# A change to a kernel

A Trainium2 kernel in raw Bass. Each change is traced through the code before it is run; then its result is given, and at the end why.

## The inputs

From the reference program:

~~~python
kernel_name = 'mk_rec_standalone_d1_rec_r8_857b22'
~~~

The reference program's inputs, by name, type and shape:

~~~text
r_x: int32 [1024, 100]
L0_rec_W1: float32 [256, 5000]
L0_rec_b1: float32 [256]
L0_rec_W2: float32 [625, 256]
L0_rec_b2: float32 [625]
~~~

## The kernel

This version passes the check below.

~~~python
import concourse.bass as bass
import concourse.mybir as mybir
from contextlib import ExitStack
BATCH, IDS, N_IDS, D, CLASSES = 1024, 100, 5000, 256, 625
P = 128
LO = 128
LO_BITS = 7
HI = -(-N_IDS // LO)
TILE = 128
TILES = BATCH // TILE
BANK = 512
D_HALVES = D // P
CUT = min(CLASSES, BANK)
HOT_ROWS = 32
HOT_SLOTS = 4
HOT_STEPS = TILE // HOT_ROWS
COUNT_ROWS = 16
COUNT_SLOTS = 2
COUNT_STEPS = TILE // COUNT_ROWS
ROWS_PER_BANK = COUNT_ROWS // 2
CHUNKS = 8
CHUNK_HI = HI // CHUNKS
STAGES = 3
HI_CUTS = [0, 4, 8, 13, 18, 23, 28, 34, 40]
assert HOT_STEPS == HOT_SLOTS and HI_CUTS[-1] == HI and len(HI_CUTS) == COUNT_STEPS + 1
assert CHUNK_HI * CHUNKS == HI and ROWS_PER_BANK * HI <= BANK
def recommender(nc, ids, w1, b1, w2, b2, out):
    f32, f32r, bf16, i32 = mybir.dt.float32, mybir.dt.float32r, mybir.dt.bfloat16, mybir.dt.int32
    ALU, ACT = mybir.AluOpType, mybir.ActivationFunctionType
    with ExitStack() as ctx:
        def sb(name, shape, dt):
            return ctx.enter_context(nc.sbuf_tensor(name, shape, dt))
        def sem(name):
            return ctx.enter_context(nc.semaphore(name))
        ids_i = sb("ids_i", [IDS, BATCH], i32)
        lows_i = sb("lows_i", [IDS, BATCH], i32)
        wrap = lows_i[:, :].bitcast(f32)
        lows = sb("lows", [IDS, BATCH, 2], bf16)
        highs = sb("highs", [IDS, BATCH, 2], bf16)
        digit = sb("digit", [P, LO], bf16)
        hot = sb("hot", [IDS, HOT_SLOTS, HOT_ROWS, LO + HI], bf16)
        bits = sb("bits", [P, 2, HI, TILE], f32r)
        w_stage = sb("w_stage", [P, STAGES, CHUNK_HI, D], f32)
        w_parts = sb("w_parts", [P, HI, 2, D], f32r)
        w2_s = sb("w2_s", [P, D_HALVES, CLASSES], f32)
        b1_s = sb("b1_s", [P, D_HALVES], f32)
        b2_s = sb("b2_s", [P, CLASSES], f32)
        ident = sb("ident", [P, P], f32)
        h_high = sb("h_high", [TILE, D], f32)
        h = sb("h", [TILE, D], f32)
        hT = sb("hT", [P, D_HALVES, TILE], f32)
        y = sb("y", [TILE, CLASSES], f32)
        counts = ctx.enter_context(nc.psum_tensor("counts", [P, COUNT_SLOTS, 2, BANK], f32))
        acc = ctx.enter_context(nc.psum_tensor("acc", [TILE, 2, BANK], f32))
        fin = ctx.enter_context(nc.psum_tensor("fin", [P, 2 * BANK], f32))
        hT_psum = fin[:, BANK + 128:BANK + 128 + D].rearrange("p (c b) -> p c b", c=D_HALVES)
        ids_landed = [sem(f"ids_landed{n}") for n in range(2)]
        small_landed = sem("small_landed")
        w_landed = [sem(f"w_landed{s}") for s in range(STAGES)]
        const_made = sem("const_made")
        vec_chain = sem("vec_chain")
        digits_int = sem("digits_int")
        digits_ready = sem("digits_ready")
        w_high_ready = sem("w_high_ready")
        w_ready = sem("w_ready")
        hot_ready = sem("hot_ready")
        counted = sem("counted")
        bits_ready = sem("bits_ready")
        acc_ready = sem("acc_ready")
        h_high_ready = sem("h_high_ready")
        h_ready = sem("h_ready")
        hT_in_psum = sem("hT_in_psum")
        hT_ready = sem("hT_ready")
        fin_ready = sem("fin_ready")
        y_ready = sem("y_ready")
        y_stored = sem("y_stored")
        pieces = [(0, TILE), (TILE, BATCH)]
        def turns(eng, first, last, turn, **how):
            with eng.Fori(0, (last - first + 1) // 2) as pair:
                turn(pair * 2 + first, 1, **how)
                turn(pair * 2 + first + 1, 0, **how)
        block = ctx.enter_context(nc.Block())
        @block.sync
        def _(sp):
            for n, (lo, hi) in enumerate(pieces):
                sp.dma_start(ids_i[:, lo:hi], ids[:, lo:hi]).then_inc(ids_landed[n], 16)
            for c in range(CHUNKS):
                if c >= STAGES:
                    sp.wait_ge(w_ready, c - STAGES + 1)
                sp.dma_start(w_stage[:, c % STAGES], w1[:, c * CHUNK_HI:(c + 1) * CHUNK_HI, :])\
                    .then_inc(w_landed[c % STAGES], 16)
            with sp.Fori(0, TILES) as t:
                sp.wait_ge(y_ready, t + 1)
                sp.dma_start(out[bass.ds(t * TILE, TILE), :], y[:, :]).then_inc(y_stored, 16)
            sp.wait_ge(y_stored, 16 * TILES)
        @block.gpsimd
        def _(pool):
            nc.gpsimd.iota(digit[:, :], pattern=[[1, LO]], base=0, channel_multiplier=0,
                           allow_small_or_imprecise_dtypes=True).then_inc(const_made, 1)
            nc.gpsimd.memset(ident[:, :], 0.0).then_inc(const_made, 1)
            pool.wait_ge(const_made, 2)
            nc.gpsimd.affine_select(out=ident[:, :], in_=ident[:, :], compare_op=ALU.not_equal, fill=1.0,
                                    base=0, pattern=[[-1, P]], channel_multiplier=1).then_inc(const_made, 1)
        @block.vector
        def _(dve):
            def cut(piece):
                lo, hi = pieces[piece]
                x, low = ids_i[:, lo:hi], lows_i[:, lo:hi]
                dve.wait_ge(ids_landed[piece], 16)
                nc.vector.tensor_scalar(wrap[:, lo:hi], x, 0.0, float(N_IDS + 1), ALU.is_lt, ALU.mult)\
                    .then_inc(vec_chain, 1)
                dve.wait_ge(vec_chain, 3 * piece + 1)
                nc.vector.tensor_tensor(x, x, wrap[:, lo:hi], ALU.add).then_inc(vec_chain, 1)
                dve.wait_ge(vec_chain, 3 * piece + 2)
                nc.vector.tensor_scalar(low, x, LO - 1, None, ALU.bitwise_and).then_inc(vec_chain, 1)
                dve.wait_ge(vec_chain, 3 * piece + 3)
                nc.vector.tensor_scalar(x, x, LO_BITS, None, ALU.arith_shift_right).then_inc(digits_int, 1)
            def one_hot(t, step):
                rows = bass.ds(t * TILE + step * HOT_ROWS, HOT_ROWS)
                for digits, at, n in ((lows, 0, LO), (highs, LO, HI)):
                    last = nc.vector.tensor_tensor(
                        hot[:, step, :, at:at + n].rearrange("m b (v w) -> m b v w", w=2),
                        digits[:, rows, :].unsqueeze(2).broadcast_to([IDS, HOT_ROWS, n // 2, 2]),
                        digit[0:IDS, 0:n].rearrange("m (v w) -> m v w", w=2).unsqueeze(1)
                        .broadcast_to([IDS, HOT_ROWS, n // 2, 2]), ALU.is_equal)
                last.then_inc(hot_ready, 1)
            def one_hot_again(t, step):
                dve.wait_ge(counted, (t - 1) * COUNT_STEPS + (step + 1) * (COUNT_STEPS // HOT_STEPS))
                one_hot(t, step)
            def split_low(c):
                ks = slice(c * CHUNK_HI, (c + 1) * CHUNK_HI)
                dve.wait_ge(w_high_ready, c + 1)
                nc.vector.tensor_tensor(w_parts[:, ks, 1, :], w_stage[:, c % STAGES],
                                        w_parts[:, ks, 0, :].bitcast(f32), ALU.subtract).then_inc(w_ready, 1)
            def add_halves(t, half, first):
                dve.wait_ge(h_high_ready, t + 1)
                if not first:
                    dve.wait_ge(hT_in_psum, t)
                nc.vector.tensor_tensor(h[:, :], acc[:, half, D:2 * D], h_high[:, :], ALU.add)\
                    .then_inc(h_ready, 1)
            def finish(t, first):
                dve.wait_ge(fin_ready, t + 1)
                if not first:
                    dve.wait_ge(y_stored, t * 16)
                nc.vector.tensor_tensor(y[:, :], fin[:, 0:CLASSES], b2_s[:, :], ALU.add)\
                    .then_inc(y_ready, 1)
            def turn(t, half, hots=True, first=False):
                for step in range(HOT_STEPS):
                    if hots:
                        one_hot_again(t + 2, step)
                    if step == 1:
                        add_halves(t, half, first)
                finish(t, first)
            cut(0)
            dve.wait_ge(const_made, 1)
            dve.wait_ge(digits_ready, 1)
            for step in range(HOT_STEPS - 1):
                one_hot(0, step)
            cut(1)
            one_hot(0, HOT_STEPS - 1)
            dve.wait_ge(digits_ready, 2)
            for step in range(HOT_STEPS):
                split_low(2 * step)
                split_low(2 * step + 1)
                one_hot_again(1, step)
            dve.wait_ge(digits_ready, TILES)
            dve.wait_ge(small_landed, 3 * 16)
            turn(0, 0, first=True)
            turns(dve, 1, TILES - 4, turn)
            turn(TILES - 3, 1)
            turn(TILES - 2, 0, hots=False)
            turn(TILES - 1, 1, hots=False)
        @block.scalar
        def _(act):
            act.dma_start(w2_s[:, :, :], w2).then_inc(small_landed, 16)
            act.dma_start(b1_s[:, :], b1).then_inc(small_landed, 16)
            act.dma_start(b2_s[:, :], b2.broadcast_to([P, CLASSES])).then_inc(small_landed, 16)
            def widen(t):
                lo, hi = t * TILE, (t + 1) * TILE
                act.wait_ge(digits_int, 1 if hi <= pieces[0][1] else 2)
                for src, dst in ((lows_i, lows), (ids_i, highs)):
                    last = nc.scalar.activation(
                        dst[:, lo:hi, :], src[:, lo:hi].unsqueeze(2).broadcast_to([IDS, hi - lo, 2]), ACT.Copy)
                last.then_inc(digits_ready, 1)
            def split_high(c):
                act.wait_ge(w_landed[c % STAGES], 16 * (c // STAGES + 1))
                nc.scalar.activation(w_parts[:, c * CHUNK_HI:(c + 1) * CHUNK_HI, 0, :], w_stage[:, c % STAGES],
                                     ACT.Copy).then_inc(w_high_ready, 1)
            def to_bits(t, half, step, fresh=False):
                rows = bits[:, half, :, step * COUNT_ROWS:(step + 1) * COUNT_ROWS]
                act.wait_ge(counted, t * COUNT_STEPS + step + 1)
                if step == 0 and not fresh:
                    act.wait_ge(acc_ready, t - 1)
                nc.scalar.activation(
                    rows.rearrange("p k (x b) -> p x b k", x=2),
                    counts[:, step % COUNT_SLOTS, :, 0:ROWS_PER_BANK * HI]
                    .rearrange("p x (b k) -> p x b k", k=HI), ACT.Sign).then_inc(bits_ready, 1)
            def take_high(t, half, first):
                act.wait_ge(acc_ready, t + 1)
                if not first:
                    act.wait_ge(h_ready, t)
                nc.scalar.activation(h_high[:, :], acc[:, half, 0:D], ACT.Copy).then_inc(h_high_ready, 1)
            def take_hT(t, first):
                act.wait_ge(hT_in_psum, t + 1)
                if not first:
                    act.wait_ge(fin_ready, t)
                for c in range(D_HALVES):
                    last = nc.scalar.activation(hT[:, c, :], hT_psum[:, c, :], ACT.Identity, bias=b1_s[:, c:c + 1])
                last.then_inc(hT_ready, 1)
            def turn(t, half, bits_too=True, first=False):
                take_high(t, half, first)
                for step in range(COUNT_STEPS):
                    if bits_too:
                        to_bits(t + 2, half, step)
                    if step == 1:
                        take_hT(t, first)
            widen(0)
            for step in range(COUNT_STEPS):
                if step % 2 == 0 and step // 2 < STAGES:
                    split_high(step // 2)
                if step == COUNT_STEPS - 4:
                    widen(1)
                to_bits(0, 0, step, fresh=True)
            split_high(3)
            for step in range(COUNT_STEPS):
                if step < CHUNKS - 4:
                    split_high(step + 4)
                to_bits(1, 1, step, fresh=True)
                if step + 2 < TILES:
                    widen(step + 2)
            act.wait_ge(small_landed, 3 * 16)
            turn(0, 0, first=True)
            turns(act, 1, TILES - 4, turn)
            turn(TILES - 3, 1)
            turn(TILES - 2, 0, bits_too=False)
            turn(TILES - 1, 1, bits_too=False)
        @block.tensor
        def _(pe):
            def count(t, step, first=False):
                if step % (HOT_ROWS // COUNT_ROWS) == 0:
                    pe.wait_ge(hot_ready, t * HOT_STEPS + step // (HOT_ROWS // COUNT_ROWS) + 1)
                if not (first and step < COUNT_SLOTS):
                    pe.wait_ge(bits_ready, t * COUNT_STEPS + step - COUNT_SLOTS + 1)
                for r in range(COUNT_ROWS):
                    row = step * COUNT_ROWS + r
                    digits = hot[:, row // HOT_ROWS, row % HOT_ROWS, :]
                    at = (r % ROWS_PER_BANK) * HI
                    last = nc.tensor.matmul(counts[:, step % COUNT_SLOTS, r // ROWS_PER_BANK, at:at + HI],
                                            digits[:, 0:LO], digits[:, LO:LO + HI], start=True, stop=True)
                last.then_inc(counted, 1)
            def first_layer(t, half, step, first=False, fresh=False):
                if step == 0:
                    pe.wait_ge(bits_ready, (t + 1) * COUNT_STEPS)
                    if not fresh:
                        pe.wait_ge(h_ready, t - 1)
                for k in range(HI_CUTS[step], HI_CUTS[step + 1]):
                    if first and k % CHUNK_HI == 0:
                        pe.wait_ge(w_ready, k // CHUNK_HI + 1)
                    last = nc.tensor.matmul(acc[:, half, :], bits[:, half, k, :],
                                            w_parts[:, k].rearrange("p x d -> p (x d)"),
                                            start=(k == 0), stop=(k == HI - 1))
                if step == COUNT_STEPS - 1:
                    last.then_inc(acc_ready, 1)
            def transpose_h(t):
                pe.wait_ge(h_ready, t + 1)
                for c in range(D_HALVES):
                    last = nc.tensor.transpose(hT_psum[:, c, :], h[:, c * P:(c + 1) * P], ident[:, :])
                last.then_inc(hT_in_psum, 1)
            def second_layer(t, first=False):
                pe.wait_ge(hT_ready, t + 1)
                if not first:
                    pe.wait_ge(y_ready, t)
                for lo, hi in ((0, CUT), (CUT, CLASSES)):
                    for c in range(D_HALVES):
                        last = nc.tensor.matmul(fin[:, lo:hi], hT[:, c, :], w2_s[:, c, lo:hi],
                                                start=(c == 0), stop=(c == D_HALVES - 1))
                last.then_inc(fin_ready, 1)
            def turn(t, half, count_too=True, first=False):
                for step in range(COUNT_STEPS):
                    if count_too:
                        count(t + 2, step)
                    first_layer(t + 1, 1 - half, step, fresh=first)
                    if step == 1:
                        transpose_h(t)
                    if step == 3:
                        second_layer(t, first)
            for step in range(COUNT_STEPS):
                count(0, step, first=True)
            for step in range(COUNT_STEPS):
                first_layer(0, 0, step, first=True, fresh=True)
                if step % 2 == 1:
                    count(1, step - 1)
                    count(1, step)
            pe.wait_ge(const_made, 3)
            pe.wait_ge(small_landed, 3 * 16)
            turn(0, 0, first=True)
            turns(pe, 1, TILES - 4, turn)
            turn(TILES - 3, 1)
            turn(TILES - 2, 0, count_too=False)
            transpose_h(TILES - 1)
            second_layer(TILES - 1)
def kernel(r_x, L0_rec_W1, L0_rec_b1, L0_rec_W2, L0_rec_b2):
    import numpy as np
    import concourse.bacc as bacc
    from concourse.bass_utils import run_bass_kernel_spmd
    w1 = np.zeros((HI * LO, D), np.float32)
    w1[:N_IDS] = np.asarray(L0_rec_W1).T
    arrays = {
        "ids": np.ascontiguousarray(np.asarray(r_x).T),
        "w1": np.ascontiguousarray(w1.reshape(HI, LO, D).transpose(1, 0, 2)),
        "b1": np.ascontiguousarray(np.asarray(L0_rec_b1).reshape(D_HALVES, P).T),
        "w2": np.ascontiguousarray(np.asarray(L0_rec_W2).T.reshape(D_HALVES, P, CLASSES).transpose(1, 0, 2)),
        "b2": np.ascontiguousarray(np.asarray(L0_rec_b2).reshape(1, CLASSES)),
    }
    nc = bacc.Bacc("TRN2", target_bir_lowering=False, num_devices=1)
    drams = [nc.dram_tensor(name, a.shape, mybir.dt.from_np(a.dtype), kind="ExternalInput").ap()
             for name, a in arrays.items()]
    out = nc.dram_tensor("out", (BATCH, CLASSES), mybir.dt.float32, kind="ExternalOutput").ap()
    recommender(nc, *drams, out)
    return run_bass_kernel_spmd(nc, [arrays], core_ids=[0]).results[0]["out"]
~~~

## The check

Each version is built for the chip and then run in the instruction-level simulator with its race detector on. The run must end, and the outputs must be finite and agree with the reference within bounds. A version can fail by a data race, a semaphore race, a deadlock, NaN or inf, wrong values, a read of memory that it has not written, or a refusal by the build. The simulator fills memory that was never written with NaN and refuses most reads of bytes that still belong to an earlier tile.

## Change 1, to the kernel above

~~~diff
--- before.py
+++ after.py
@@ -18,12 +18,13 @@
 COUNT_SLOTS = 2
 COUNT_STEPS = TILE // COUNT_ROWS
 ROWS_PER_BANK = COUNT_ROWS // 2
-CHUNKS = 8
+CHUNKS = 10
 CHUNK_HI = HI // CHUNKS
+PE_CHUNKS = 6
 STAGES = 3
 HI_CUTS = [0, 4, 8, 13, 18, 23, 28, 34, 40]
 assert HOT_STEPS == HOT_SLOTS and HI_CUTS[-1] == HI and len(HI_CUTS) == COUNT_STEPS + 1
-assert CHUNK_HI * CHUNKS == HI and ROWS_PER_BANK * HI <= BANK
+assert CHUNK_HI * CHUNKS == HI and CHUNK_HI * D == 2 * BANK and ROWS_PER_BANK * HI <= BANK
 def recommender(nc, ids, w1, b1, w2, b2, out):
     f32, f32r, bf16, i32 = mybir.dt.float32, mybir.dt.float32r, mybir.dt.bfloat16, mybir.dt.int32
     ALU, ACT = mybir.AluOpType, mybir.ActivationFunctionType
@@ -46,15 +47,17 @@
         b1_s = sb("b1_s", [P, D_HALVES], f32)
         b2_s = sb("b2_s", [P, CLASSES], f32)
         ident = sb("ident", [P, P], f32)
+        neg_ident = sb("neg_ident", [P, P], f32r)
         h_high = sb("h_high", [TILE, D], f32)
         h = sb("h", [TILE, D], f32)
         hT = sb("hT", [P, D_HALVES, TILE], f32)
         y = sb("y", [TILE, CLASSES], f32)
         counts = ctx.enter_context(nc.psum_tensor("counts", [P, COUNT_SLOTS, 2, BANK], f32))
-        acc = ctx.enter_context(nc.psum_tensor("acc", [TILE, 2, BANK], f32))
+        acc = ctx.enter_context(nc.psum_tensor("acc", [TILE, 2 * BANK], f32))
         fin = ctx.enter_context(nc.psum_tensor("fin", [P, 2 * BANK], f32))
+        diffs = [acc, fin]
         hT_psum = fin[:, BANK + 128:BANK + 128 + D].rearrange("p (c b) -> p c b", c=D_HALVES)
-        ids_landed = [sem(f"ids_landed{n}") for n in range(2)]
+        ids_landed = [sem(f"ids_landed{n}") for n in range(3)]
         small_landed = sem("small_landed")
         w_landed = [sem(f"w_landed{s}") for s in range(STAGES)]
         const_made = sem("const_made")
@@ -62,7 +65,10 @@
         digits_int = sem("digits_int")
         digits_ready = sem("digits_ready")
         w_high_ready = sem("w_high_ready")
-        w_ready = sem("w_ready")
+        neg_ident_ready = sem("neg_ident_ready")
+        w_diff = sem("w_diff")
+        w_low_pe = sem("w_low_pe")
+        w_low_dve = sem("w_low_dve")
         hot_ready = sem("hot_ready")
         counted = sem("counted")
         bits_ready = sem("bits_ready")
@@ -74,7 +80,7 @@
         fin_ready = sem("fin_ready")
         y_ready = sem("y_ready")
         y_stored = sem("y_stored")
-        pieces = [(0, TILE), (TILE, BATCH)]
+        pieces = [(0, TILE), (TILE, 2 * TILE), (2 * TILE, BATCH)]
         def turns(eng, first, last, turn, **how):
             with eng.Fori(0, (last - first + 1) // 2) as pair:
                 turn(pair * 2 + first, 1, **how)
@@ -86,7 +92,11 @@
                 sp.dma_start(ids_i[:, lo:hi], ids[:, lo:hi]).then_inc(ids_landed[n], 16)
             for c in range(CHUNKS):
                 if c >= STAGES:
-                    sp.wait_ge(w_ready, c - STAGES + 1)
+                    before = c - STAGES
+                    if before < PE_CHUNKS:
+                        sp.wait_ge(w_diff, before + 1)
+                    else:
+                        sp.wait_ge(w_low_dve, before - PE_CHUNKS + 1)
                 sp.dma_start(w_stage[:, c % STAGES], w1[:, c * CHUNK_HI:(c + 1) * CHUNK_HI, :])\
                     .then_inc(w_landed[c % STAGES], 16)
             with sp.Fori(0, TILES) as t:
@@ -131,12 +141,13 @@
                 ks = slice(c * CHUNK_HI, (c + 1) * CHUNK_HI)
                 dve.wait_ge(w_high_ready, c + 1)
                 nc.vector.tensor_tensor(w_parts[:, ks, 1, :], w_stage[:, c % STAGES],
-                                        w_parts[:, ks, 0, :].bitcast(f32), ALU.subtract).then_inc(w_ready, 1)
+                                        w_parts[:, ks, 0, :].bitcast(f32), ALU.subtract)\
+                    .then_inc(w_low_dve, 1)
             def add_halves(t, half, first):
                 dve.wait_ge(h_high_ready, t + 1)
                 if not first:
                     dve.wait_ge(hT_in_psum, t)
-                nc.vector.tensor_tensor(h[:, :], acc[:, half, D:2 * D], h_high[:, :], ALU.add)\
+                nc.vector.tensor_tensor(h[:, :], acc[:, half * BANK + D:half * BANK + 2 * D], h_high[:, :], ALU.add)\
                     .then_inc(h_ready, 1)
             def finish(t, first):
                 dve.wait_ge(fin_ready, t + 1)
@@ -160,8 +171,10 @@
             one_hot(0, HOT_STEPS - 1)
             dve.wait_ge(digits_ready, 2)
             for step in range(HOT_STEPS):
-                split_low(2 * step)
-                split_low(2 * step + 1)
+                if PE_CHUNKS + step < CHUNKS:
+                    split_low(PE_CHUNKS + step)
+                if step == HOT_STEPS - 1:
+                    cut(2)
                 one_hot_again(1, step)
             dve.wait_ge(digits_ready, TILES)
             dve.wait_ge(small_landed, 3 * 16)
@@ -177,7 +190,7 @@
             act.dma_start(b2_s[:, :], b2.broadcast_to([P, CLASSES])).then_inc(small_landed, 16)
             def widen(t):
                 lo, hi = t * TILE, (t + 1) * TILE
-                act.wait_ge(digits_int, 1 if hi <= pieces[0][1] else 2)
+                act.wait_ge(digits_int, 1 + [hi <= end for _, end in pieces].index(True))
                 for src, dst in ((lows_i, lows), (ids_i, highs)):
                     last = nc.scalar.activation(
                         dst[:, lo:hi, :], src[:, lo:hi].unsqueeze(2).broadcast_to([IDS, hi - lo, 2]), ACT.Copy)
@@ -186,6 +199,11 @@
                 act.wait_ge(w_landed[c % STAGES], 16 * (c // STAGES + 1))
                 nc.scalar.activation(w_parts[:, c * CHUNK_HI:(c + 1) * CHUNK_HI, 0, :], w_stage[:, c % STAGES],
                                      ACT.Copy).then_inc(w_high_ready, 1)
+            def take_low(c):
+                act.wait_ge(w_diff, c + 1)
+                nc.scalar.activation(w_parts[:, c * CHUNK_HI:(c + 1) * CHUNK_HI, 1, :],
+                                     diffs[c % 2][:, :].rearrange("p (k d) -> p k d", d=D), ACT.Copy)\
+                    .then_inc(w_low_pe, 1)
             def to_bits(t, half, step, fresh=False):
                 rows = bits[:, half, :, step * COUNT_ROWS:(step + 1) * COUNT_ROWS]
                 act.wait_ge(counted, t * COUNT_STEPS + step + 1)
@@ -199,7 +217,7 @@
                 act.wait_ge(acc_ready, t + 1)
                 if not first:
                     act.wait_ge(h_ready, t)
-                nc.scalar.activation(h_high[:, :], acc[:, half, 0:D], ACT.Copy).then_inc(h_high_ready, 1)
+                nc.scalar.activation(h_high[:, :], acc[:, half * BANK:half * BANK + D], ACT.Copy).then_inc(h_high_ready, 1)
             def take_hT(t, first):
                 act.wait_ge(hT_in_psum, t + 1)
                 if not first:
@@ -214,17 +232,25 @@
                         to_bits(t + 2, half, step)
                     if step == 1:
                         take_hT(t, first)
+            act.wait_ge(const_made, 3)
+            nc.scalar.activation(neg_ident[:, :], ident[:, :], ACT.Copy, scale=-1.0).then_inc(neg_ident_ready, 1)
             widen(0)
+            split_high(0)
+            split_high(1)
+            take_low(0)
+            split_high(2)
+            for n in range(COUNT_STEPS // 2):
+                to_bits(0, 0, 2 * n, fresh=True)
+                to_bits(0, 0, 2 * n + 1, fresh=True)
+                take_low(n + 1)
+                split_high(n + 3)
+                if n == 2:
+                    widen(1)
+            take_low(5)
+            split_high(7)
             for step in range(COUNT_STEPS):
-                if step % 2 == 0 and step // 2 < STAGES:
-                    split_high(step // 2)
-                if step == COUNT_STEPS - 4:
-                    widen(1)
-                to_bits(0, 0, step, fresh=True)
-            split_high(3)
-            for step in range(COUNT_STEPS):
-                if step < CHUNKS - 4:
-                    split_high(step + 4)
+                if step + 8 < CHUNKS:
+                    split_high(step + 8)
                 to_bits(1, 1, step, fresh=True)
                 if step + 2 < TILES:
                     widen(step + 2)
@@ -255,8 +281,12 @@
                         pe.wait_ge(h_ready, t - 1)
                 for k in range(HI_CUTS[step], HI_CUTS[step + 1]):
                     if first and k % CHUNK_HI == 0:
-                        pe.wait_ge(w_ready, k // CHUNK_HI + 1)
-                    last = nc.tensor.matmul(acc[:, half, :], bits[:, half, k, :],
+                        c = k // CHUNK_HI
+                        if c < PE_CHUNKS:
+                            pe.wait_ge(w_low_pe, PE_CHUNKS)
+                        else:
+                            pe.wait_ge(w_low_dve, c - PE_CHUNKS + 1)
+                    last = nc.tensor.matmul(acc[:, half * BANK:(half + 1) * BANK], bits[:, half, k, :],
                                             w_parts[:, k].rearrange("p x d -> p (x d)"),
                                             start=(k == 0), stop=(k == HI - 1))
                 if step == COUNT_STEPS - 1:
@@ -284,14 +314,32 @@
                         transpose_h(t)
                     if step == 3:
                         second_layer(t, first)
-            for step in range(COUNT_STEPS):
-                count(0, step, first=True)
+            def subtract_high(c):
+                pe.wait_ge(w_high_ready, c + 1)
+                if c >= 2:
+                    pe.wait_ge(w_low_pe, c - 1)
+                per_bank = CHUNK_HI // 2
+                for bank in range(2):
+                    ks = slice(bank * per_bank, (bank + 1) * per_bank)
+                    to = diffs[c % 2][:, bank * BANK:(bank + 1) * BANK]
+                    nc.tensor.matmul(to, ident[:, :], w_stage[:, c % STAGES, ks].rearrange("p k d -> p (k d)"),
+                                     start=True, stop=False)
+                    last = nc.tensor.matmul(to, neg_ident[:, :], w_parts[:, c * CHUNK_HI:(c + 1) * CHUNK_HI, 0, :]
+                                            [:, ks, :], start=False, stop=True)
+                last.then_inc(w_diff, 1)
+            pe.wait_ge(const_made, 3)
+            pe.wait_ge(neg_ident_ready, 1)
+            subtract_high(0)
+            subtract_high(1)
+            for n in range(COUNT_STEPS // 2):
+                count(0, 2 * n, first=True)
+                count(0, 2 * n + 1, first=True)
+                subtract_high(n + 2)
             for step in range(COUNT_STEPS):
                 first_layer(0, 0, step, first=True, fresh=True)
                 if step % 2 == 1:
                     count(1, step - 1)
                     count(1, step)
-            pe.wait_ge(const_made, 3)
             pe.wait_ge(small_landed, 3 * 16)
             turn(0, 0, first=True)
             turns(pe, 1, TILES - 4, turn)
~~~

### Trace

1. Hunks in order.
- Constants: `CHUNKS` 8→10, so `CHUNK_HI` 5→4; `PE_CHUNKS = 6`; a new assert.
- Buffers: `neg_ident` (f32r) added; `acc` becomes flat `[TILE, 2 * BANK]`; `diffs = [acc, fin]`; three `ids_landed`.
- Semaphores: `w_ready` splits into `w_low_pe` and `w_low_dve`; `w_diff` and `neg_ident_ready` are new.
- `pieces` now has three ranges.
- SP: the `w_stage` refill waits on `w_diff` or `w_low_dve`.
- DVE: `split_low` covers chunks 6..9 only; `cut(2)` sits in the tile 1 loop.
- ACT: `widen` index, `take_low`, flat `acc` slices, new prologue order.
- PE: `first_layer` waits, `subtract_high`, new prologue; the `const_made` wait moves earlier.

2. Sizes. 4·10 = 40 = `HI`, and 4·256 = 1024 = 2·512, so the asserts hold. `w_stage` shrinks from 3·5·256·4 = 15360 to 12288 bytes per partition, while `neg_ident` adds 512. PSUM is counts 4 banks + acc 2 + fin 2 = 8, unchanged. Space closes.

3. Operands of `subtract_high`. Each output is one bank, 512 fp32. The first matmul is fp32 by fp32 with `start=True`; the second is f32r by f32r with `start=False`. Both write the same columns of one bank, so the second accumulates onto set bits, as the Trainium skill's PSUM page describes. The second's moving operand is `[128, 2, 256]`, 512 elements, against a flat 512-column output; element counts agree. The arithmetic is stage minus high, which is the low part. `neg_ident` is written by ACT from `ident` after `const_made` 3, and PE waits `neg_ident_ready` 1. No unwritten bytes are read.

4. PSUM reuse by `diffs`. Chunk 2 writes `acc` again: `if c >= 2: pe.wait_ge(w_low_pe, c - 1)` gives 1, which is `take_low(0)`. Chunk 5 waits 4, which is `take_low(3)`, the last reader of `fin`. `first_layer(0, ...)` waits `w_low_pe` 6 before its first matmul into `acc`, so both `acc` and `fin` are drained by then. Closed by `pe.wait_ge(w_low_pe, PE_CHUNKS)`.

5. `w_stage` reuse. Chunk 3 overwrites slot 0 after `w_diff` 1; PE reached that through `w_high_ready` 1, so both readers are done. Chunk 8 takes slot 2 after `w_diff` 6 (chunk 5). Chunk 9 takes slot 0 after `w_low_dve` 1, meaning `split_low(6)` has read chunk 6. The landing counts are 16, 32, 48, and 64 for chunk 9. Each next DMA on a semaphore follows the previous one's full count. No semaphore race here.

6. Prologue of tile 0. ACT order: high 0, high 1, low 0, high 2; then for n = 0..3 two `to_bits`, `take_low(n+1)`, `split_high(n+3)`; then `take_low(5)`, `split_high(7)`. PE order: subtract 0, 1; then two counts and `subtract_high(n + 2)`.
- n=0: `subtract_high(2)` needs `w_high_ready` 3 and `w_low_pe` 1, both issued before `to_bits`. `take_low(1)` needs `w_diff` 2, already met.
- n=1: `subtract_high(3)` needs high 3, issued after `take_low(1)`. Met.
- n=3: `subtract_high(5)` needs `w_high_ready` 6 and `w_low_pe` 4, both from n=2 on ACT.
- `take_low(5)` needs `w_diff` 6 from that call. `widen(1)` waits `digits_int` 2, from `cut(1)`, which needs `ids_landed[1]`.
This stretch runs through. At its end `w_high_ready` can be 8, for chunks 0..7.

7. Is the third piece of digits produced before ACT blocks on it? ACT then enters the tile 1 loop. Step 0: `if step + 8 < CHUNKS` gives 8 < 10, so `split_high(8)` brings `w_high_ready` to 9. Next is `to_bits(1, 1, 0, fresh=True)`, waiting `counted` 9. Then `widen(2)`: lo = 256, hi = 384, and the piece ends are 128, 256, 1024, so the index is 2 and the wait is `digits_int` 3. The third increment comes only from `cut(2)`.

8. DVE reaches `cut(2)` as follows. Step 0: `split_low(6)` needs `w_high_ready` 7, then one-hot for `counted` 2. Step 1: `split_low(7)` needs 8. Step 2: `split_low(8)` needs 9. All are met. Step 3 first runs `split_low(PE_CHUNKS + step)`, because 9 < 10, and its line is `dve.wait_ge(w_high_ready, c + 1)`, value 10. Only after that call comes `if step == HOT_STEPS - 1: cut(2)`.

9. Who supplies the tenth `w_high_ready`? Only `split_high(9)`, issued by ACT at step 1 of the tile 1 loop, behind `widen(2)` of step 0. The calls before `widen(2)` are chunks 0..8, nine increments. ACT thus holds at `digits_int` ≥ 3 while the value is 2; DVE holds at `w_high_ready` ≥ 10 while the value is 9. Each increment sits behind the other engine's wait in that engine's own stream. The Trainium skill's PSUM page calls the ScalarE and VectorE queues strict FIFO, so neither can be overtaken.

10. Could another engine free this? PE can issue `first_layer` for tile 0 up to chunk 8 (`w_low_dve` 3) at the most, and its counts for tile 1 stop earlier on `bits_ready`: `count(1, 3)` needs 8 + 3 - 2 + 1 = 10, while ACT has signalled only 9. SP can deliver chunk 9 once `w_low_dve` is 1, but landing it increments `w_landed[0]`, not `w_high_ready`. Neither missing value has another source.

11. Remaining places. The flat slices `half * BANK + D` address the same bytes as before. `vec_chain` waits for piece 2 are 7, 8, 9, consistent with three increments per cut. No earlier race shows among the accesses traced.

12. Weighing. The cycle ACT `widen(2)` → DVE `cut(2)` → DVE `split_low(9)` → ACT `split_high(9)` holds whatever the timing. The only lesser doubt is the builder's view of the mixed-rank matmul operand, whose sizes agree. The forecast is a run that stops with ACT and DVE waiting on each other, before any output row is stored.

Verdict before the run: it deadlocks (chance of passing: 3 in 100).

### Result

The version deadlocked.

~~~text
DeadlockException: Deadlock detected!
simulate(): machine quiescent with 59 timeline(s) still parked — deadlock:
  core 0 I-143: parked on SemWait { wait: SyncWait { sync_type: semaphore, id: 111, ant_name: Some("w_high_ready"), wait_mode: sem_ge_imm, wait_value: Some(10), wait_reg: None }, receive_overhead_ns: 7 }
  core 0 I-1890: parked on SemWait { wait: SyncWait { sync_type: semaphore, id: 96, ant_name: Some("barrier_Pool_Activation_PE_DVE_SP_gather"), wait_mode: sem_ge_imm, wait_value: Some(4), wait_reg: None }, receive_overhead_ns: 8 }
  core 0 I-1893: parked on SemWait { wait: SyncWait { sync_type: semaphore, id: 125, ant_name: Some("y_ready"), wait_mode: sem_ge_reg, wait_value: None, wait_reg: Some("SP_tmp_77") }, receive_overhead_ns: 0 }
  core 0 I-422: parked on SemWait { wait: SyncWait { sync_type: semaphore, id: 109, ant_name: Some("digits_int"), wait_mode: sem_ge_imm, wait_value: Some(3), wait_reg: None }, receive_overhead_ns: 8 }
[cut]
~~~

## Trying a fix

Step 9 found this fault: I-143 waits for `w_high_ready` 10, as DVE's `split_low(9)` does, and I-422 for `digits_int` 3, as ACT's `widen(2)` does. The repair must put `cut(2)` ahead of `split_low(9)`; ACT's order then needs no change.

~~~diff
--- before.py
+++ after.py
@@ -172,8 +172,8 @@
             dve.wait_ge(digits_ready, 2)
             for step in range(HOT_STEPS):
+                if step == HOT_STEPS - 1:
+                    cut(2)
                 if PE_CHUNKS + step < CHUNKS:
                     split_low(PE_CHUNKS + step)
-                if step == HOT_STEPS - 1:
-                    cut(2)
                 one_hot_again(1, step)
             dve.wait_ge(digits_ready, TILES)
~~~

Before `cut(2)`, DVE now needs `w_high_ready` 9, which `split_high(8)` supplies ahead of `widen(2)`, and `counted` 6 from tile 0. `digits_int` 3 then releases ACT for `split_high(9)`. Piece 2 uses columns 256 to 1023, apart from those of the earlier `widen` calls, and its `vec_chain` counts stay 7 to 9. The remaining risk is a later race or wrong value that the stop hid; the waits on `acc`, `fin` and `w_stage` make that unlikely. Chance of passing: 90 in 100.

The patched version passed the check.

The run confirms that the cycle is gone in the simulator and that no hidden second fault fails the check; the patched version was not run on a chip. The patch cures the fault by order alone and adds no wait. It keeps the whole change, but `split_low(9)` now also stands behind `cut(2)` and so behind `ids_landed[2]`. The try's "must" is too strong: issuing `split_high(9)` ahead of `widen(2)` on ACT would break the same cycle.

## Why change 1 failed

The rule is from the code: semaphore waits in program order must not form a cycle across engines. In the first kernel `cut(1)` covered all remaining columns and stood before every `split_low`, so no digits that ACT widened waited on a later split of the weights. The strict FIFO queues leave no way round such a cycle, so a chip would hang as well (not run).

The trace in hindsight. Steps 7 to 9 decided it, and the message bears them out. Step 10 correctly rules out PE and SP as sources, though its bound of chunk 8 is loose: `count(1, 3)` stands right after step 3 of `first_layer(0, ...)`, so PE stops there with chunk 4. The doubt in step 12 about the mixed-rank matmul operand is settled for build and simulator, since the failing version was built and ran and the patched version passed with that line unchanged. The pass also agrees with steps 4 and 5 on the order of the diff buffers and stage slots, in the simulator only.

To carry over. When a change splits a producing step and moves its last part later in one engine's stream, list for each engine the waits ahead of each increment and check that no chain of waits, over two engines or more, leads back to its own start.
